# Startup zeroing: the memsets behind the scatter-buffer clear and the hidden buffer, their semaphore, and the early Vector order

A Trainium2 kernel in raw Bass, reviewed for correctness before it was run.

## The reference

~~~python
import numpy as np
import jax
import jax.numpy as jnp
def _softmax(x, axis=-1):
    return jax.nn.softmax(x, axis=axis)
def _gelu(x):
    return jax.nn.gelu(x, approximate=True)
def _silu(x):
    return jax.nn.silu(x)
def _sigmoid(x):
    return jax.nn.sigmoid(x)
def _layernorm(x, axis=-1, eps=1e-05):
    m = jnp.mean(x, axis=axis, keepdims=True)
    v = jnp.var(x, axis=axis, keepdims=True)
    return (x - m) / jnp.sqrt(v + eps)
def _scatter_add(tgt, idx, src, axis=0):
    return tgt.at[idx].add(src)
def _segment_sum(src, seg, n):
    return jax.ops.segment_sum(src, seg, n)
kernel_name = 'mk_prb_d2_jaxref_r8_e9495f'
def setup_inputs(seed: int=0):
    np.random.seed(seed)
    _w = jnp.asarray
    def _L0_attn_setup():
        import jax, jax.numpy as jnp
        import numpy as np
        D = 128
        H = 16
        HD = D // H
        EPS = 1e-06
        def _rmsnorm(x, w):
            xf = x.astype(jnp.float32)
            var = jnp.mean(xf * xf, axis=-1, keepdims=True)
            return (w * (xf * jax.lax.rsqrt(var + EPS))).astype(x.dtype)
        key = jax.random.key(seed)
        ks = jax.random.split(key, 10)
        B, N = (2, 256)
        s = 0.02
        return {'x': jax.random.normal(ks[0], (B, N, D), jnp.float32), 'Wq': jax.random.normal(ks[1], (D, D + H), jnp.float32) * s, 'bq': jnp.zeros((D + H,), jnp.float32), 'Wk': jax.random.normal(ks[2], (D, D), jnp.float32) * s, 'bk': jnp.zeros((D,), jnp.float32), 'Wv': jax.random.normal(ks[3], (D, D), jnp.float32) * s, 'bv': jnp.zeros((D,), jnp.float32), 'Wo': jax.random.normal(ks[4], (D, D), jnp.float32) * s, 'bo': jnp.zeros((D,), jnp.float32), 'qn_w': jnp.ones((HD,), jnp.float32), 'kn_w': jnp.ones((HD,), jnp.float32)}
    _L0_attn_in = _L0_attn_setup()
    def _L0_ffn_setup():
        import jax, jax.numpy as jnp
        import numpy as np
        B, S, D = (2, 256, 128)
        E, K, F = (16, 2, 64)
        FS = 128
        key = jax.random.key(seed)
        ks = jax.random.split(key, 8)
        def w(k, shape, fan_in):
            return jax.random.normal(k, shape, jnp.float32) / np.sqrt(fan_in).astype(np.float32)
        return {'x': jax.random.normal(ks[0], (B, S, D), jnp.float32), 'Wr': w(ks[1], (D, E), D), 'Wg': w(ks[2], (E, D, F), D), 'Wu': w(ks[3], (E, D, F), D), 'Wd': w(ks[4], (E, F, D), F), 'Sg': w(ks[5], (D, FS), D), 'Su': w(ks[6], (D, FS), D), 'Sd': w(ks[7], (FS, D), FS)}
    _L0_ffn_in = _L0_ffn_setup()
    def _L1_attn_setup():
        import jax, jax.numpy as jnp
        import numpy as np
        NUM_HEADS = 16
        key = jax.random.key(seed)
        kx, kq, kk, kv = jax.random.split(key, 4)
        N, S, D = (2, 512, 128)
        scale = 1.0 / np.sqrt(D)
        x = jax.random.normal(kx, (N, S, D), dtype=jnp.float32)
        Wq = jax.random.normal(kq, (D, D), dtype=jnp.float32) * scale
        Wk = jax.random.normal(kk, (D, D), dtype=jnp.float32) * scale
        Wv = jax.random.normal(kv, (D, D), dtype=jnp.float32) * scale
        return {'x': x, 'Wq': Wq, 'Wk': Wk, 'Wv': Wv}
    _L1_attn_in = _L1_attn_setup()
    def _L1_ffn_setup():
        import jax, jax.numpy as jnp
        import numpy as np
        E = 8
        TOPK = 2
        def _moe_forward(x, Wg, W1, W2, W3):
            B, S, D = x.shape
            xt = x.reshape(-1, D)
            T = xt.shape[0]
            logits = xt @ Wg.T
            scores = jax.nn.softmax(logits, axis=-1)
            w, idx = jax.lax.top_k(scores, TOPK)
            w = w / (w.sum(axis=-1, keepdims=True) + 1e-20)
            cw = jnp.zeros((T, E), xt.dtype).at[jnp.arange(T)[:, None], idx].add(w)
            h = jax.nn.silu(jnp.einsum('td,ehd->teh', xt, W1)) * jnp.einsum('td,ehd->teh', xt, W3)
            out = jnp.einsum('teh,edh->ted', h, W2)
            y = jnp.einsum('te,ted->td', cw, out)
            return y.reshape(B, S, D)
        key = jax.random.key(seed)
        k0, k1, k2, k3, k4 = jax.random.split(key, 5)
        B, S, D, H = (1, 256, 128, 352)
        scale = 0.02
        x = jax.random.normal(k0, (B, S, D), jnp.float32)
        Wg = jax.random.normal(k1, (E, D), jnp.float32) * scale
        W1 = jax.random.normal(k2, (E, H, D), jnp.float32) * scale
        W2 = jax.random.normal(k3, (E, D, H), jnp.float32) * scale
        W3 = jax.random.normal(k4, (E, H, D), jnp.float32) * scale
        return {'x': x, 'Wg': Wg, 'W1': W1, 'W2': W2, 'W3': W3}
    _L1_ffn_in = _L1_ffn_setup()
    _d = {'L0_attn_x': _L0_attn_in['x'], 'L0_attn_Wq': _L0_attn_in['Wq'], 'L0_attn_bq': _L0_attn_in['bq'], 'L0_attn_Wk': _L0_attn_in['Wk'], 'L0_attn_bk': _L0_attn_in['bk'], 'L0_attn_Wv': _L0_attn_in['Wv'], 'L0_attn_bv': _L0_attn_in['bv'], 'L0_attn_Wo': _L0_attn_in['Wo'], 'L0_attn_bo': _L0_attn_in['bo'], 'L0_attn_qn_w': _L0_attn_in['qn_w'], 'L0_attn_kn_w': _L0_attn_in['kn_w'], 'L0_ffn_Wr': _L0_ffn_in['Wr'], 'L0_ffn_Wg': _L0_ffn_in['Wg'], 'L0_ffn_Wu': _L0_ffn_in['Wu'], 'L0_ffn_Wd': _L0_ffn_in['Wd'], 'L0_ffn_Sg': _L0_ffn_in['Sg'], 'L0_ffn_Su': _L0_ffn_in['Su'], 'L0_ffn_Sd': _L0_ffn_in['Sd'], 'L1_attn_Wq': _L1_attn_in['Wq'], 'L1_attn_Wk': _L1_attn_in['Wk'], 'L1_attn_Wv': _L1_attn_in['Wv'], 'L1_ffn_Wg': _L1_ffn_in['Wg'], 'L1_ffn_W1': _L1_ffn_in['W1'], 'L1_ffn_W2': _L1_ffn_in['W2'], 'L1_ffn_W3': _L1_ffn_in['W3']}
    _x0 = _d['L0_attn_x']
    _d['L0_attn_x'] = jax.random.normal(jax.random.fold_in(jax.random.key(seed), 1), (4, 512, 128), dtype=_x0.dtype)
    del _x0
    return _d
def reference(L0_attn_x, L0_attn_Wq, L0_attn_bq, L0_attn_Wk, L0_attn_bk, L0_attn_Wv, L0_attn_bv, L0_attn_Wo, L0_attn_bo, L0_attn_qn_w, L0_attn_kn_w, L0_ffn_Wr, L0_ffn_Wg, L0_ffn_Wu, L0_ffn_Wd, L0_ffn_Sg, L0_ffn_Su, L0_ffn_Sd, L1_attn_Wq, L1_attn_Wk, L1_attn_Wv, L1_ffn_Wg, L1_ffn_W1, L1_ffn_W2, L1_ffn_W3):
    def _L0_attn_ref(x, Wq, bq, Wk, bk, Wv, bv, Wo, bo, qn_w, kn_w):
        import jax, jax.numpy as jnp
        import numpy as np
        D = 128
        H = 16
        HD = D // H
        EPS = 1e-06
        def _rmsnorm(x, w):
            xf = x.astype(jnp.float32)
            var = jnp.mean(xf * xf, axis=-1, keepdims=True)
            return (w * (xf * jax.lax.rsqrt(var + EPS))).astype(x.dtype)
        B, N, _ = x.shape
        qg = x @ Wq + bq
        Q, gate = (qg[..., :D], qg[..., D:])
        K = x @ Wk + bk
        V = x @ Wv + bv
        Q = Q.reshape(B, N, H, HD).transpose(0, 2, 1, 3)
        K = K.reshape(B, N, H, HD).transpose(0, 2, 1, 3)
        V = V.reshape(B, N, H, HD).transpose(0, 2, 1, 3)
        Q = _rmsnorm(Q, qn_w)
        K = _rmsnorm(K, kn_w)
        scores = jnp.einsum('bhqd,bhkd->bhqk', Q, K) / jnp.sqrt(jnp.float32(HD))
        attn = jax.nn.softmax(scores.astype(jnp.float32), axis=-1).astype(Q.dtype)
        out = jnp.einsum('bhqk,bhkd->bhqd', attn, V)
        out = out.transpose(0, 2, 1, 3)
        out = out * jax.nn.sigmoid(gate)[..., None]
        out = out.reshape(B, N, D)
        return out @ Wo + bo
    def _L0_ffn_ref(x, Wr, Wg, Wu, Wd, Sg, Su, Sd):
        import jax, jax.numpy as jnp
        import numpy as np
        B, S, D = (2, 256, 128)
        E, K, F = (16, 2, 64)
        FS = 128
        b, s, d = x.shape
        T = b * s
        xf = x.reshape(T, d)
        shared = jax.nn.silu(xf @ Sg) * (xf @ Su) @ Sd
        probs = jax.nn.softmax(xf @ Wr, axis=-1)
        topk_p, topk_i = jax.lax.top_k(probs, K)
        n_exp = Wr.shape[1]
        cw = jnp.zeros((T, n_exp), x.dtype).at[jnp.arange(T)[:, None], topk_i].add(topk_p)
        def step(acc, ew):
            wg, wu, wd, c = ew
            y = jax.nn.silu(xf @ wg) * (xf @ wu) @ wd
            return (acc + y * c[:, None], None)
        routed, _ = jax.lax.scan(step, jnp.zeros_like(xf), (Wg, Wu, Wd, cw.T))
        return (routed + shared).reshape(b, s, d)
    def _L1_attn_ref(x, Wq, Wk, Wv):
        import jax, jax.numpy as jnp
        import numpy as np
        NUM_HEADS = 16
        N, S, D = x.shape
        H = NUM_HEADS
        hd = D // H
        q = (x @ Wq.T).reshape(N, S, H, hd).transpose(0, 2, 1, 3)
        k = (x @ Wk.T).reshape(N, S, H, hd).transpose(0, 2, 1, 3)
        v = (x @ Wv.T).reshape(N, S, H, hd).transpose(0, 2, 1, 3)
        energy = jnp.einsum('nhqd,nhkd->nhqk', q, k)
        attn = jax.nn.softmax(energy / jnp.sqrt(jnp.float32(hd)), axis=3)
        out = jnp.einsum('nhql,nhld->nhqd', attn, v)
        return out.transpose(0, 2, 1, 3).reshape(N, S, D)
    def _L1_ffn_ref(x, Wg, W1, W2, W3):
        import jax, jax.numpy as jnp
        import numpy as np
        E = 8
        TOPK = 2
        def _moe_forward(x, Wg, W1, W2, W3):
            B, S, D = x.shape
            xt = x.reshape(-1, D)
            T = xt.shape[0]
            logits = xt @ Wg.T
            scores = jax.nn.softmax(logits, axis=-1)
            w, idx = jax.lax.top_k(scores, TOPK)
            w = w / (w.sum(axis=-1, keepdims=True) + 1e-20)
            cw = jnp.zeros((T, E), xt.dtype).at[jnp.arange(T)[:, None], idx].add(w)
            h = jax.nn.silu(jnp.einsum('td,ehd->teh', xt, W1)) * jnp.einsum('td,ehd->teh', xt, W3)
            out = jnp.einsum('teh,edh->ted', h, W2)
            y = jnp.einsum('te,ted->td', cw, out)
            return y.reshape(B, S, D)
        return _moe_forward(x, Wg, W1, W2, W3)
    x = L0_attn_x
    xn = _layernorm(x, axis=-1)
    x = x + _L0_attn_ref(xn, L0_attn_Wq, L0_attn_bq, L0_attn_Wk, L0_attn_bk, L0_attn_Wv, L0_attn_bv, L0_attn_Wo, L0_attn_bo, L0_attn_qn_w, L0_attn_kn_w) + _L0_ffn_ref(xn, L0_ffn_Wr, L0_ffn_Wg, L0_ffn_Wu, L0_ffn_Wd, L0_ffn_Sg, L0_ffn_Su, L0_ffn_Sd)
    xn = _layernorm(x, axis=-1)
    x = x + _L1_attn_ref(xn, L1_attn_Wq, L1_attn_Wk, L1_attn_Wv) + _L1_ffn_ref(xn, L1_ffn_Wg, L1_ffn_W1, L1_ffn_W2, L1_ffn_W3)
    return x
_drawn_inputs = setup_inputs
def setup_inputs(seed=0):
    import zlib
    import numpy as np
    out = dict(_drawn_inputs(seed))
    spreads = {'L0_attn_bq': (0.0, 0.8),
     'L0_attn_bk': (0.0, 0.8),
     'L0_attn_bv': (0.0, 0.653),
     'L0_attn_bo': (0.0, 0.1),
     'L0_attn_qn_w': (1.0, 0.6),
     'L0_attn_kn_w': (1.0, 0.6)}
    factors = {'L0_attn_Wq': 8.0,
     'L0_attn_Wk': 8.0,
     'L0_attn_Wv': 8.0,
     'L0_attn_Wo': 5.08,
     'L1_ffn_Wg': 8.0,
     'L1_ffn_W1': 8.0,
     'L1_ffn_W2': 8.0,
     'L1_ffn_W3': 8.0,
     'L1_attn_Wq': 2.84,
     'L1_attn_Wk': 2.796}
    for name, (base, spread) in spreads.items():
        noise = np.random.default_rng([zlib.crc32(name.encode()), seed]).standard_normal(out[name].shape)
        drawn = base * np.exp(spread * noise) if base else spread * noise
        out[name] = jnp.asarray(drawn.astype(out[name].dtype))
    for name, factor in factors.items():
        out[name] = (out[name] * factor).astype(out[name].dtype)
    return out
~~~

## The kernel before

This version passed the check below.

Parts that the change does not touch are left out, as marked.

~~~python
import concourse.bass as bass
from concourse import mybir
from contextlib import ExitStack
import struct
F32 = mybir.dt.float32
BF16 = mybir.dt.bfloat16
I32 = mybir.dt.int32
ACT = mybir.ActivationFunctionType
ALU = mybir.AluOpType
AXIS = mybir.AxisListType
B, N, D = 4, 512, 128
H, HD = 16, 8
P = 128
J = N // P
T = B * J
G, HG = 4, 4
FULL = G // 2
VPAIR = 3 * (HD + 1)
VROW = H // 2 * VPAIR + 16
STACK = 9 * HD
MAXROWS = 3
SLOTS = 7
BANK = 512
HIDS = 5
PROBS = 4
PER = 2
PAIRS = J // PER
LN_EPS = 1e-5
CONSTS = 2
RMS_EPS = 1e-6
SCALE = float(HD) ** -0.5
TWO_ONES = struct.unpack("<f", b"\x80\x3f\x80\x3f")[0]
NOT_THERE = -1.0
TAKEN = -2.0
TR = T // 2
E = (16, 8)
Q = (8, 6)
NB = (32, 24)
WORK = (31, 23)
CHUNKS = (1, 3)
ROWS = ((P,), (P, P, 96))
WROW = (256, 2 * 352 + 3 * P)
WBUF = (24, 6)
VGW = (160, 136)
def seq(A):
    return A % B
def blocks_of(l, q):
    return range(4 * q, min(4 * q + 4, WORK[l]))
def groups_before(r, q, n):
    line = [(r2, q2) for r2 in range(4) for q2 in range(Q[r2 // 2])]
# ... lines 51 to 60 left out
AT_WORK = {('XT', 0): 33}
FILLS = {"AT", "DN", "E", "GG", "GU", "M", "NT", "OT", "OY", "QK", "QV", "RK",
         "SD", "SG", "SU", "UU", "VG", "XG", "XT"}
ORDER = {
    "PE": """
XT QV4 SU SG XT SG QK2 QV4 RK M5 QK M2 SD XT M QK M2 SU M5 XT M6 NT QV M QV M3 SD M QV2 M E M E M2 E M E4 M2
E3 PV E M NT M2 E2 M E M E M E M PV E2 M QK E3 QK M E M3 QV M2 E2 QV M E3 M3 PV M4 NT M E3 M2 E M2 QV M2 E PV
E2 M E M2 E QV E2 M2 E2 AT NT E M2 E M PV E M E M E2 M2 E M E M XG M E2 M E GU M E M E XG E3 PV M E NT E3 XG E
RK M E2 PV GU E SG M E2 M PV M2 DN GU E SU AT E DN M E M OT M E M E OY E QK M XG M3 E M GU E M E2 DN PV NT M
E2 M E SU M3 QK M E XG M4 PV M E M E SG E M2 E2 XG GU E M3 DN SD M E M E GU E M PV M NT M E XG DN E XG E M3 GU
E M2 GU M E2 SD XG M DN M2 E M E2 DN E4 M3 PV E2 M2 NT GU M2 DN E2 M2 E PV E M XG M E2 M E2 M GU M E M2 E AT
E3 M2 PV NT E2 M3 E2 M E XG E2 PV M E M2 E M GU E2 M E2 M2 PV M2 E M E4 DN AT E4 M PV E NT M E M E OT M2 XG M3
E2 DN GU M3 XT M2 PV M3 E QK OY E M XG M E3 M2 E DN M2 E QK E3 M GU E2 PV NT M2 E M E M DN E M XG VG E M5 PV M
E2 XT AT M E QK E2 VG M E VG NT VG E M2 E3 M DN M2 E M2 E XG E M E2 GU E PV E RK E3 M E M GU M2 E PV E2 XG M
E2 M QK M2 NT M E GU DN E M2 E M PV M E M3 E2 M2 PV M E2 M2 E2 M2 E DN M E M DN NT M E M3 E M E M PV M E2 M E
M E AT E3 M4 OT M E3 PV NT M E3 M2 E3 M E M PV E2 M2 E2 OY E M2 E3 M E PV E M E M4 XG E3 M GG2 UU E M2 E UU NT
E2 M UU GG AT E PV E2 M E DN E M E PV E M2 E XG M E2 M E XT M2 E4 PV E M2 E2 M2 QK E GG UU M GG2 NT E PV QK AT
UU E2 OT M UU VG E M E M OY DN E M E M VG E M3 E M PV M E2 M2 XT E M E M E M XG2 E VG M2 NT E M2 E VG GG2 UU
M2 GG E UU M E UU PV E M DN M2 E2 M3 QK E M E M E M QK E M E2 M2 RK E2 PV NT E2 M3 E M5 GG UU2 M GG M E PV E
M2 E M2 GG E M UU M XG M E2 M2 E NT E DN M2 E2 M E M2 E M E PV E M E M E2 M2 E2 M E3 M2 PV M2 E2 M NT UU GG2
UU GG UU E M2 E XG M3 E M DN E2 AT E3 PV M E2 M4 E4 PV M GG UU GG NT M UU GG M UU E M E2 M E M E M E DN E M2
E2 M E PV M AT E XG M E2 M2 E2 M PV E2 M E M3 E M E M3 GG NT GG E UU GG E UU2 E2 PV E DN E M3 E M E M E2 M PV
E2 M XG E M E M E M E PV M E NT E2 M E M2 E M GG M UU2 GG UU E2 GG M PV XG E2 M E M DN M E M2 E4 M3 AT E M E M
E NT PV E M E2 M2 E M4 PV M4 UU GG2 UU E GG E M UU E NT M E M E2 XG E2 DN E M E4 M2 E PV E M2 E2 M PV E2 M3 E
XG M E GG2 UU M UU M3 E GG UU M2 E M E NT M AT E2 DN M E2 M E M E2 PV M E M E3 M E M2 E2 PV E2 M4 E M E UU GG2
UU GG UU E M NT M2 E3 M E M XG DN M E M4 E M PV M2 E3 PV M E M E2 M GG M UU E GG M AT E M2 GG NT UU M2 E2 PV M
E M UU E2 M4 E M2 E PV E M5 DN M E3 M3 E4 AT E2 M NT PV M E2 M E M E M2 E M4 E2 PV E M E M E2 M E M E M2 E2 NT
E M E3 M E M E PV E M2 E M E M E5 PV NT E9 PV AT E9 PV E7 PV2 AT
""",
    "ACT": """
XN XT XN XT SH2 HI2 MI2 SU SG2 RT XN SS XT XN QK SU QK HI XT NT HI E GS E9 SS E NT E10 QK E QK E2 HI E3 NT E5
PO E7 GS NT HI E9 XG E2 RT E2 GU E3 XG E NT E7 XG E SS E GU SG E PO DN E SU E DN E OT GU E3 XG E QK E GU E2 DN
NT E3 QK E SU E2 XG E2 SG XG GU E DN E3 GU HI E NT E XG E2 XG DN E GU2 XG E DN E5 DN E2 HI E2 NT E PO E2 GU DN
E XG E7 GU E3 NT E6 XG E5 GU E GS E PO E4 DN E6 NT E OT E XG E XN DN E XT GU QK E GS E XG E3 HI E2 DN QK E4 NT
E2 GU E2 XG DN E XN PO XT E3 HI E2 QK NT E6 DN E RT E XG E GU E7 GU E4 XG E2 QK NT E GU DN E9 DN E PO DN E NT
E10 OT E2 HI NT E18 XG E PO E GG2 E UU E2 NT UU HI E GG E UU E4 XN E DN E3 XG E4 XT E6 GG QK UU GG E NT E HI
GG PO UU OT E UU E QK E2 DN E4 HI XN E4 XT E XG E NT E GG E GG UU E RT GG UU E UU E XG DN E5 QK E4 QK E2 NT E2
GG UU E GG E2 PO UU GG E UU XG E4 NT DN E14 UU NT GG2 E2 UU GG UU E4 XG E4 DN E5 PO E GG UU GG UU NT GG UU E3
HI E7 DN E4 XG E HI E5 GG E UU GG E NT UU GG UU E3 DN E8 PO E XG E2 NT E4 GG UU E UU GG UU E GG E XG E3 DN E10
NT E2 GG UU GG E UU GG E UU NT E4 XG E4 PO E8 DN E2 GG2 UU XG UU E2 GG UU E NT E3 DN E14 PO GG E UU GG UU E GG
UU NT E5 XG DN E7 GG E UU E GG NT E2 GG UU E2 UU E5 PO DN E7 NT E16 NT E15 PO NT E25 PO
""",
    "DVE": """
LN XV CS LN QQ2 SJ QQ SJ QQ SJ NH SJ NH QV4 RE2 PT2 GA2 HAND QV4 RT RW LN SL SS LN NM M17 SW M QV M2 QV M3 SD
M QV M3 QV M5 SS M GS M5 NM SD M9 QV M4 QV M7 QV M7 QV M3 RT AT M12 RW GA M SL M SS M NM GA M3 GA AT GS HAND
M4 OY GA M6 SW M GA M13 GA M3 GA M2 SD GA M9 GA SD M GA M11 GA M8 AT GA M4 HAND M8 GA M4 YC M AT LN GS M13 GA
M OY M6 YC M2 LN M5 GA VG M5 AT M2 VG M VG2 M3 RT M4 RW M GA SL M3 GA M8 GA M HAND M19 GS M3 AT M8 SW M4 OY M9
GA M YC GA LN GA AT M13 YC GA2 HAND M2 AT M GA VG M OY M LN M7 VG M5 VG M VG M3 GA RT M GA M2 GA RW M12 SL M9
GA2 M6 GA M4 SW M15 GA M GA2 M5 HAND M AT M6 GA M GA M GA M8 AT M10 GA M GA M GA M12 HAND XA M GA M3 GA M GA
YC M8 AT M13 GA2 M GA HAND M4 YC M8 GA2 M4 GA M3 AT M4 XA M10 GA3 M17 GA M AT GA M6 GA M15 AT M23 XA YC AT YC
AT XA
""",
    "POOL": """
LN2 SX4 VS SQ LN GA SC2 BO LN SC2 GA MP BO SC PT2 SQ BO MP SC BO SC2 MP2 PT2 MP SQ GA SC2 GA3 SC MP SC4 GA2 SC
MP GA3 PT GA MP GA PT MP YG4 MP GA YG LN YG2 GA YG MP GA PT LN GA MP PT GA SC MP SC2 GA SC GA SC MP SC3 MP PT
YG4 MP GA3 LN YG4 PT MP GA PT GA2 LN PT MP GA3 MP SC GA MP GA2 SC3 MP SC GA3 SC3 MP GA3 MP GA3 YG2 PT MP YG2
GA3 YG2 MP YG PT MP GA3 YG GA2 MP GA MP GA3 MP GA3 MP YG MP YG3 MP YG4
""",
    "SP": """
ZERO PW RF2 WL2 ZERO NT WL2 RF WL2 PW WL NT RF WL2 RF XL WL XL WL NT WL2 RF NT WL3 XL WL2 XL NT WL3 RF PW XL
YS WL2 YS RF XL WL2 NT WL4 XL YS WL2 XL YS WL RF XL WL NT WL2 YS XL WL2 YS WL2 YS NT RF XL YS WL4 XL NT WL2 RF
WL PW WL XL RF WL NT YS WL3 XL WL2 YS WL RF NT WL XL YS WL YS XL WL4 NT WL2 RF YS PW NT RF YS RF YS WL NT WL2
YS XL NT RF WL2 XL2 WL NT RF WL2 YS XL PW NT WL RF WL4 NT XL RF YS WL RF WL3 NT PW WL RF YS NT WL3 XL WL YS NT
RF WL2 XL RF WL NT WL4 YS2 XL NT RF XL WL3 NT YS RF WL RF WL3 NT XL2 WL PW YS NT WL2 RF WL2 YS RF NT WL4 XL NT
RF WL RF YS OUT NT YS RF OUT YS NT3 OUT2
""",
}
SLOT = """
06152430615420361542036154204612463214061324046013624051413250154315240312405132450132541265023645213604561032651032
64521405326014215364021534620154035610243516204315246105342015320412360541635402654014261534621356423165401360524610
52461053421035246035246301243615306154206153420163540631524631203124503621540634210653024153241063541025630415634015
26340152603124056312450612465301264350162356014236540126315406125046123564120534162053124053160235106253062415306241
# ... lines 133 to 141 left out
SHARED = (0, 1, 3, 2)
PART_OF = {("DVE", "PT"): slice(0, 2), ("POOL", "PT"): slice(2, None), ("DVE", "SS"): slice(1, None),
           ("ACT", "SS"): slice(1, None), ("DVE", "NM"): slice(1, None), ("ACT", "QK"): slice(2, None)}
def stages_of(kind):
    if kind in ("SG", "SU", "SD"):
        seqs = SHARED
    elif kind in ("QV", "SS", "NM", "GS", "BO", "OT", "OY"):
        seqs = range(B)
    elif kind in ("VG", "XA"):
        seqs = range(B, 2 * B)
    else:
        seqs = range(2 * B)
    rounds = range(2) if kind in ("ZERO", "GU") else range(2, 4) if kind in ("GG", "UU") else range(4)
    if kind in ("XT", "LN", "XN", "HAND", "PW", "SS", "NM", "GS", "BO", "SG", "SU", "SD", "OT", "OY", "XA"):
        return [(kind, A) for A in seqs]
    if kind == "SQ":
        return [(kind, A) for A in range(1, B)]
    if kind == "QV":
        return [(kind, A, j) for A in seqs for j in range(J)]
    if kind in ("QQ", "SX", "SJ"):
        return [(kind, j) for j in range(J)]
    if kind in ("RE", "MI", "SH", "NH"):
        return [(kind, half) for half in range(2)]
    if kind in ("CS", "VS", "XV"):
        return [(kind, 0)]
    if kind in ("VG", "QK", "HI", "PT"):
        return [(kind, A, a) for A in seqs for a in range(2)]
    if kind == "M":
        return [(kind, A, g, u) for A in seqs for g in range(G) for u in range(HG * J)]
    if kind == "E":
        return [(kind, A, g, j, a) for A in seqs for g in range(G) for j in range(J) for a in range(HG)]
    if kind == "PV":
        return [(kind, A, g, p) for A in seqs for g in range(G) for p in range(PAIRS)]
    if kind in ("RF", "MP", "NT"):
        return [(kind, A, g) for A in seqs for g in range(G)]
    if kind in ("PO", "AT"):
        return [(kind, A, f) for A in seqs for f in range(FULL)]
    if kind == "OUT":
        return [(kind, s) for s in range(B)]
    if kind in ("ZERO", "RT", "RW", "RK", "SL", "SW"):
        return [(kind, r) for r in rounds]
    if kind in ("SC", "YG"):
        return [(kind, r, k) for r in rounds for k in range(TR)]
    if kind == "YC":
        return [(kind, r, h) for r in rounds for h in range(2)]
    if kind == "WL":
# ... lines 188 to 192 left out
def order_of(engine, gated):
    order, left = [], {"GA": [("GA", *stage) for stage in gated]}
    for word in ORDER[engine].split():
        kind = word.rstrip("0123456789")
# ... lines 197 to 201 left out
        for _ in range(int(word[len(kind):] or 1)):
            order.append(queue.pop(0))
    assert not any(left[kind] for kind in left if kind != "GA" or engine in ("DVE", "POOL")), left
    return order
class Plan:
# ... lines 207 to 221 left out
    def down_of(self, n):
        kind, *rest = self.gated_stages[n]
        return {"SG": ("SD", *rest), "GU": ("DN", *rest), "GG": ("DN", *rest[:2])}[kind]
def both_layers(nc, hbm):
    plan = Plan()
    with ExitStack() as ctx:
        def sb(name, shape, dt=F32):
            return ctx.enter_context(nc.sbuf_tensor(name, shape, dt))
        def sem(name):
            return ctx.enter_context(nc.semaphore(name))
# ... lines 232 to 275 left out
        mxT = sb("mxT", [MAXROWS * HG * J, 2, P], BF16)
        probsT = sb("probsT", [P, PROBS, HG, N])
        pv_sb = sb("pv_sb", [P, 2, N])
        inv = sb("inv", [P, J, 2, HG])
# ... lines 280 to 310 left out
        up = sb("up", [P, 2, N])
        hid = sb("hid", [P, HIDS, N])
        ys = sb("ys", [P, 2, J, D])
        yg = sb("yg", [P, 2, J, D])
        slot = [ctx.enter_context(nc.psum_tensor(f"slot{k}", [P, BANK], F32)) for k in range(SLOTS)]
        pv_ps = ctx.enter_context(nc.psum_tensor("pv_ps", [P, BANK], F32))
        full = [sem(f"full{k}") for k in range(SLOTS)]
        free = [sem(f"free{k}") for k in range(SLOTS)]
        x_in = sem("x_in")
        x1_in = sem("x1_in")
        x_rest_in = sem("x_rest_in")
# ... lines 322 to 325 left out
        zeros_set = sem("zeros_set")
        consts_set = sem("consts_set")
        casts_set = sem("casts_set")
        hid_set = sem("hid_set")
# ... lines 330 to 387 left out
        def _(sp):
            x_tiles = hbm["x"].rearrange("(t p) d -> p t d", p=P)
            sp.dma_start(x[:, 0:J], x_tiles[:, 0:J]).then_inc(x_in, 16)
            sp.dma_start(ident[:], hbm["ident"]).then_inc(ident_in, 16)
            sp.dma_start(w_tok[:], hbm["w_tok"]).then_inc(first_in, 16)
# ... lines 393 to 403 left out
            for stage in plan.orders["SP"]:
                kind = stage[0]
                if kind == "ZERO":
                    r = stage[1]
                    if r == 0:
                        sp.wait_ge(consts_set, CONSTS)
                    sp.dma_start(hbm[f"xs{r}"].rearrange("(p c n) d -> p c (n d)", p=P, c=2),
                                 probsT[:, 0].rearrange("p h t -> p (h t)").unsqueeze(1).broadcast_to([P, 2, HG * N]))\
                      .then_inc(zeroed[r], 16)
                elif kind == "PW":
                    A = stage[1]
# ... lines 415 to 476 left out
        def _(pe):
            pe.wait_ge(zeros_set, 1)
            for stage in plan.orders["PE"]:
# ... lines 480 to 487 left out
                if kind == "XT":
                    A = stage[1]
# ... lines 490 to 525 left out
                elif kind in ("SG", "SU"):
                    A = stage[1]
# ... lines 528 to 532 left out
                elif kind == "SD":
                    A = stage[1]
# ... lines 535 to 618 left out
                elif kind == "PV":
# ... lines 620 to 624 left out
                    for j in range(PER * p, PER * p + PER):
# ... lines 626 to 628 left out
                        for a in range(HG):
                            last = nc.tensor.matmul(pv_ps[a * 32:(a + 1) * 32, 0:N], v_of(A, j, g * HG + a),
                                                    probsT[:, k % PROBS, a, :], start=(g % 2 == 0 and j == 0),
                                                    stop=(g % 2 == 1 and j == J - 1), skip_group_check=True)
                    last.then_inc(p_used, 1)
                elif kind == "AT":
                    A, f = stage[1:]
                    pe.wait_ge(pv_out, A * FULL + f + 1)
# ... lines 637 to 639 left out
                elif kind == "OT":
                    A = stage[1]
                    pe.wait_ge(*emptied(("AT", A, FULL - 1)))
                    for j in range(J):
                        last = nc.tensor.transpose(ps[:, j * P:(j + 1) * P], att[:, j, :], ident[:])
                    last.then_inc(slot_full, 1)
                elif kind == "OY":
                    A = stage[1]
# ... lines 648 to 653 left out
        def _(sc):
            sc.wait_ge(early_set, 2)
            nc.scalar.activation(warm[:], zeros[:], ACT.Sqrt)
            for stage in plan.orders["ACT"]:
# ... lines 658 to 661 left out
                if kind == "XN":
                    A = stage[1]
                    sc.wait_ge(rstd_done, A + 1)
                    if A >= B and A % 2 == 0:
                        sc.wait_ge(scattered[(A - B) // 2], 2 * TR * 16)
# ... lines 667 to 671 left out
                elif kind == "XT":
                    A = stage[1]
# ... lines 674 to 694 left out
                elif kind == "SS":
                    A = stage[1]
# ... lines 697 to 711 left out
                elif kind == "GS":
                    A = stage[1]
                    sc.wait_ge(*emptied(("QV", A, J - 1)))
                    nc.scalar.activation(gate[:, tiles(A), :], vgl[:, tiles(A), D:D + H], ACT.Tanh, scale=0.5)\
                        .then_inc(gate_done, 1)
                elif kind == "RT":
                    r = stage[1]
                    l = r // 2
# ... lines 720 to 764 left out
                elif kind == "E":
# ... lines 766 to 769 left out
                        sc.wait_ge(zeroed[0], 16)
                        sc.wait_ge(zeroed[1], 16)
                    if a == 0 and k >= PROBS:
                        sc.wait_ge(p_used, (k - PROBS) // PER + 1)
                    nc.scalar.activation(probsT[:, k % PROBS, a, :], ps[:, 0:N], ACT.Exp, scale=SCALE).then_inc(slot_free, 1)
                elif kind == "PO":
                    A, f = stage[1:]
                    sc.wait_ge(p_used, (A * G + 2 * f + 2) * PAIRS)
                    nc.scalar.activation(pv_sb[:, f % 2, :], pv_ps[:], ACT.Copy).then_inc(pv_out, 1)
                elif kind == "OT":
                    sc.wait_ge(*filled(stage))
                    nc.scalar.activation(attT[:], ps[:, 0:N], ACT.Copy).then_inc(slot_free, 1)
        @block.vector
        def _(ve):
            used = [0]
            def link(ins):
                used[0] += 1
                ins.then_inc(dve_chain, 1)
                ve.wait_ge(dve_chain, used[0])
            nc.vector.memset(minus_half[:], -0.5).then_inc(early_set, 1)
            nc.vector.memset(zeros[:], 0.0).then_inc(early_set, 1)
            ve.wait_ge(x_in, 16)
            for stage in plan.orders["DVE"]:
                kind = stage[0]
                if stage in plan.ring:
                    ps = slot[plan.ring[stage]]
                    slot_free = free[plan.ring[stage]]
                if kind == "LN":
                    A = stage[1]
                    if A == 1:
                        ve.wait_ge(x1_in, 16)
                    if A == 2:
                        ve.wait_ge(x_rest_in, 16)
                    if A >= B:
                        ve.wait_ge(*emptied(("OY", A - B)))
                        ve.wait_ge(yc_done, A - B + 1)
                    if A >= 1:
                        ve.wait_ge(rstd_done, A)
                    for j in range(J):
                        last = nc.vector.bn_stats(stats[:, j, :], x[:, J * seq(A) + j, :])
                    link(last)
                    for j in range(J):
                        last = nc.vector.bn_aggr(mv[:, j, :], stats[:, j, :])
                    link(last)
                    nc.vector.tensor_scalar(var_eps[:], mv[:, :, 1], LN_EPS, None, ALU.add).then_inc(var_done, 1)
                elif kind == "CS":
                    nc.vector.memset(probsT[:, 0], 0.0).then_inc(consts_set, 1)
                    nc.vector.memset(top2[:], NOT_THERE)
                    nc.vector.memset(ones_b[:], 1.0)
                    nc.vector.memset(no_carry[:], 0.0)
                    for l in range(2):
                        nc.vector.memset(mask[l][:, TR, :], 0.0)
                        nc.vector.memset(probs[l][:], NOT_THERE)
                    ve.wait_ge(ident_in, 16)
                    nc.vector.tensor_copy(ident_b[:], ident[:]).then_inc(casts_set, 1)
                    ve.wait_ge(casts_set, 1)
                elif kind == "XV":
                    ve.wait_ge(rstd_done, 1)
                    for j in range(J // 2, J):
                        last = nc.vector.tensor_scalar(xn[:, j, :], x[:, j, :], rstd[:, j:j + 1], shift[:, j:j + 1],
                                                       ALU.mult, ALU.add)
                    last.then_inc(xn_done, 1)
                elif kind == "QQ":
                    j = stage[1]
                    if j == 0:
                        ve.wait_ge(first_in, 48)
                    ve.wait_ge(*filled(("QV", 0, j)))
                    nc.vector.tensor_tensor(qk_tok[:, 2 * j * D:2 * (j + 1) * D], slot[plan.ring["QV", 0, j]][:, 0:2 * D],
                                            bias_tok[:, 0:2 * D], ALU.add).then_inc(qq_done, 1)
                elif kind == "QV":
                    A, j = stage[1:]
                    if A == 0:
# ... lines 842 to 846 left out
                    nc.vector.tensor_tensor(vgl[:, J * seq(A) + j, :], ps[:, 2 * D:2 * D + VGW[0]],
                                            bias_tok[:, 2 * D:2 * D + VGW[0]], ALU.add).then_inc(slot_free, 1)
                elif kind == "VG":
                    A, half = stage[1:]
                    ve.wait_ge(*filled(stage))
                    t0 = J * seq(A) + 2 * half
                    nc.vector.tensor_copy(vgl[:, t0:t0 + 2, 0:VGW[1]],
                                          ps[:, 0:2 * VGW[1]].rearrange("p (b w) -> p b w", b=2)).then_inc(slot_free, 1)
                elif kind == "SJ":
                    j = stage[1]
                    ve.wait_ge(sx_done, j + 1)
# ... lines 858 to 860 left out
                    if j % 2 == 1:
                        last.then_inc(ms_done, 1)
                elif kind == "NH":
                    h = stage[1]
                    ve.wait_ge(rms_done, h + 1)
# ... lines 866 to 882 left out
                elif kind == "SS":
                    A = stage[1]
# ... lines 885 to 887 left out
                elif kind == "NM":
                    A = stage[1]
# ... lines 890 to 894 left out
                elif kind == "GS":
                    A = stage[1]
                    ve.wait_ge(gate_done, A + 1)
                    link(nc.vector.tensor_scalar(gate_sig[:, tiles(A), :], gate[:, tiles(A), :], 1.0, 0.5,
                                                 ALU.add, ALU.mult))
                elif kind == "GA":
                    source = stage[1:]
                    n = plan.gated[source]
# ... lines 903 to 908 left out
                elif kind == "SD":
                    A = stage[1]
# ... lines 911 to 914 left out
                elif kind == "OY":
                    A = stage[1]
                    ve.wait_ge(*filled(stage))
                    ve.wait_ge(*emptied(("SD", A)))
                    if plan.before(("YC", A // 2, A % 2), stage):
                        ve.wait_ge(yc_done, A + 1)
                    xs = x[:, tiles(A), :].rearrange("p t d -> p (t d)")
                    nc.vector.tensor_tensor(xs, xs, ps[:, 0:N], ALU.add).then_inc(slot_free, 1)
                elif kind == "XA":
                    A = stage[1]
                    ve.wait_ge(*emptied(("AT", A, FULL - 1)))
                    if plan.before(("YC", A // 2, A % 2), stage):
                        ve.wait_ge(yc_done, A + 1)
                    nc.vector.tensor_tensor(x[:, tiles(A), :], x[:, tiles(A), :], att[:], ALU.add).then_inc(xa_done, 1)
                elif kind == "YC":
                    r, h = stage[1:]
                    A = 2 * r + h
                    ve.wait_ge(yg_in[r], 2 * J * (h + 1) * 16)
                    if A < B:
                        ve.wait_ge(*emptied(("SD", A)))
                        if plan.before(("OY", A), stage):
                            ve.wait_ge(*emptied(("OY", A)))
                    elif plan.before(("XA", A), stage):
                        ve.wait_ge(xa_done, A - B + 1)
                    for ab in range(2):
# ... lines 940 to 949 left out
                elif kind == "HAND":
                    A = stage[1]
                    if A < B:
                        ve.wait_ge(*emptied(("QV", A, J - 1)))
                    else:
                        ve.wait_ge(*emptied(("VG", A, 0)))
                        ve.wait_ge(*emptied(("VG", A, 1)))
                    if A >= 2:
                        ve.wait_ge(p_used, (A - 1) * G * PAIRS)
# ... lines 959 to 965 left out
                    last.then_inc(v_done, 1)
                elif kind == "RT":
                    r = stage[1]
                    l, half = r // 2, r % 2
# ... lines 970 to 972 left out
                    for A in (2 * r, 2 * r + 1):
                        if l == 0:
                            ve.wait_ge(*emptied(("QV", A, J - 1)))
                        else:
                            ve.wait_ge(*emptied(("VG", A, 0)))
                            ve.wait_ge(*emptied(("VG", A, 1)))
                    lo = VGW[l] - E[l]
                    logits = vgl[:, half * TR:(half + 1) * TR, lo:lo + E[l]]
                    link(nc.vector.tensor_reduce(lmax[:], logits, AXIS.X, ALU.max))
                    nc.vector.tensor_tensor(rl[:, :, 0:E[l]], logits, lmax[:].unsqueeze(2).broadcast_to([P, TR, E[l]]),
                                            ALU.subtract).then_inc(logits_done, 1)
                elif kind == "RW":
                    r = stage[1]
                    l = r // 2
# ... lines 987 to 1000 left out
                    nc.vector.tensor_scalar(mask[l][:, 0:TR, :], marked[l][:, :, 0:e], taken, None, ALU.is_lt)\
                        .then_inc(mask_done, 1)
                elif kind == "SL":
                    r = stage[1]
                    l = r // 2
# ... lines 1006 to 1025 left out
                    nc.vector.tensor_copy(index[r][:], place_ab[:]).then_inc(index_done, 1)
                elif kind == "SW":
                    r = stage[1]
                    l = r // 2
# ... lines 1030 to 1045 left out
                elif kind == "M":
                    A, g, u = stage[1:]
                    ve.wait_ge(*filled(stage))
                    nc.vector.tensor_reduce(mx[:, g, u // J, u % J:u % J + 1], ps[:, 0:N], AXIS.X, ALU.max)\
                        .then_inc(slot_free, 1)
                elif kind == "AT":
                    A, f = stage[1:]
                    ve.wait_ge(*filled(stage))
# ... lines 1054 to 1058 left out
                    if A * FULL + f >= 1:
                        ve.wait_ge(*emptied(("AT", (A * FULL + f - 1) // FULL, (f - 1) % FULL)))
                    src = ps[:, 0:N].rearrange("p (j h c) -> p j h c", j=J, h=HG)
                    sums = src[:, :, :, 0:2 * (HD + 1)].rearrange("p j h (s c) -> p j s h c", s=2)[:, :, :, :, HD]
# ... lines 1063 to 1074 left out
                    last.then_inc(slot_free, 1)
        @block.gpsimd
        def _(gp):
            used = [0]
            def link(ins):
                used[0] += 1
                ins.then_inc(pool_chain, 1)
                gp.wait_ge(pool_chain, used[0])
            nc.gpsimd.memset(zeros_b[:].bitcast(F32), 0.0).then_inc(zeros_set, 1)
            gp.wait_ge(zeros_set, 1)
            link(nc.gpsimd.memset(k_stack[64:96].rearrange("p h t -> p (h t)").bitcast(F32), TWO_ONES))
            link(nc.gpsimd.memset(mx_parts[:, :, MAXROWS:].rearrange("p g a h j -> p g (a h j)"), 0.0))
            gp.wait_ge(early_set, 2)
            for stage in plan.orders["POOL"]:
                kind = stage[0]
                if kind == "LN":
                    A = stage[1]
                    gp.wait_ge(var_done, A + 1)
                    if A >= 1:
                        gp.wait_ge(xn_done, A + 1)
                    link(nc.gpsimd.tensor_tensor(rstd[:], var_eps[:], minus_half[:].broadcast_to([P, J]), ALU.pow))
                    link(nc.gpsimd.tensor_tensor(shift[:], mv[:, :, 0], rstd[:], ALU.mult))
                    nc.gpsimd.tensor_scalar(shift[:], shift[:], -1.0, None, ALU.mult).then_inc(rstd_done, 1)
                    if A == 0:
                        gp.wait_ge(rstd_done, 1)
                        nc.gpsimd.memset(hid[64:P], 0.0).then_inc(consts_set, 1)
                        gp.wait_ge(consts_set, CONSTS)
                elif kind == "VS":
                    nc.gpsimd.memset(v[:], 0.0).then_inc(v_set, 1)
                    gp.wait_ge(v_set, 1)
                    for s in range(2):
                        c0 = 2 * s * (HD + 1) + HD
                        nc.gpsimd.memset(v[:, :, :, 0:H // 2 * VPAIR].rearrange("p a j (x c) -> p (a j) x c", c=VPAIR)
                                         [:, :, :, c0:c0 + 1], 1.0).then_inc(v_set, 1)
                elif kind == "SX":
                    j = stage[1]
                    gp.wait_ge(qq_done, j + 1)
                    of_tile = qk_tok[:, 2 * j * D:2 * (j + 1) * D]
                    nc.gpsimd.tensor_tensor(squares[:].rearrange("p a t -> p (a t)")[:, 2 * j * D:2 * (j + 1) * D],
                                            of_tile, of_tile, ALU.mult).then_inc(sx_done, 1)
                elif kind == "BO":
                    A = stage[1]
                    gp.wait_ge(xn_done, A + 2)
                    if A == 0:
                        gp.wait_ge(loaded, 112)
                    nc.gpsimd.tensor_tensor(x[:, tiles(A), :], x[:, tiles(A), :],
                                            bias_out[:].unsqueeze(1).broadcast_to([P, J, D]), ALU.add).then_inc(bo_done, 1)
                elif kind == "SQ":
                    A = stage[1]
                    for j in range(J):
                        gp.wait_ge(*emptied(("QV", A, j)))
                    if A >= 1:
                        gp.wait_ge(parts_done, 2 * A)
                    nc.gpsimd.tensor_tensor(squares[:].rearrange("p a t -> p (a t)"), qk_tok[:], qk_tok[:], ALU.mult)\
                        .then_inc(sq_done, 1)
                elif kind == "PT":
                    A, a = stage[1:]
                    gp.wait_ge(hi_done, 2 * A + a + 1)
                    link(nc.gpsimd.tensor_tensor(rest[:, a], qk[:, a], parts[:, a, 0], ALU.subtract))
                    link(nc.gpsimd.tensor_tensor(parts[:, a, 1], qk[:, a], parts[:, a, 0], ALU.subtract))
                    nc.gpsimd.tensor_tensor(parts[:, a, 2], rest[:, a], parts[:, a, 1], ALU.subtract)\
                        .then_inc(parts_done, 1)
                elif kind == "SC":
                    r, k = stage[1:]
                    if k == 0:
                        gp.wait_ge(zeroed[r % 2], 16)
                        gp.wait_ge(index_done, r + 1)
                    for ab in range(2):
                        gp.indirect_dma_start(hbm[f"xs{r % 2}"], bass.IndirectOffsetOnAxis(ap=index[r][:, ab, k:k + 1], axis=0),
                                              xn[:, (r % 2) * TR + k, :], None).then_inc(scattered[r], 16)
                elif kind == "YG":
                    r, k = stage[1:]
                    h, j = k // J, k % J
                    if k == 0:
                        for part in range(2):
                            gp.wait_ge(ys_out[r][part], 16 * (Q[r // 2] // 2))
                    if j == 0 and 2 * r + h >= 1:
                        gp.wait_ge(yc_done, 2 * r + h)
                    for ab in range(2):
                        gp.indirect_dma_start(yg[:, ab, j, :], None, hbm[f"ys{r}"],
                                              bass.IndirectOffsetOnAxis(ap=index[r][:, ab, k:k + 1], axis=0))\
                          .then_inc(yg_in[r], 16)
                elif kind == "GA":
                    source = stage[1:]
                    n = plan.gated[source]
                    rows = {"SG": P, "GU": 64, "GG": ROWS[1][source[3]] if source[0] == "GG" else 0}[source[0]]
                    gp.wait_ge(*emptied(source))
                    if source[0] != "GU":
                        gp.wait_ge(*emptied(({"SG": "SU", "GG": "UU"}[source[0]], *source[1:])))
                    if n >= HIDS:
                        gp.wait_ge(*filled(plan.down_of(n - HIDS)))
                    nc.gpsimd.tensor_tensor(hid[0:rows, n % HIDS, :], th[0:rows, n % 2, :], up[0:rows, n % 2, :], ALU.mult)\
                        .then_inc(h_done, 1)
                elif kind == "MP":
                    A, g = stage[1:]
                    for u in range(HG * J):
                        gp.wait_ge(*emptied(("M", A, g, u)))
                    hi, mid, lo = (mx_parts[:, g, a] for a in range(MAXROWS))
                    link(nc.gpsimd.tensor_scalar(mx_neg[:], mx[:, g], -1.0, None, ALU.mult))
                    link(nc.gpsimd.tensor_copy(hi, mx_neg[:]))
                    link(nc.gpsimd.tensor_tensor(mx_rest[:], mx_neg[:], hi, ALU.subtract))
                    link(nc.gpsimd.tensor_copy(mid, mx_rest[:]))
                    nc.gpsimd.tensor_tensor(lo, mx_rest[:], mid, ALU.subtract).then_inc(mxp_done, 1)
def kernel(**inputs):
    import numpy as np
# ... lines 1180 to 1214 left out
    for name, z in arrays.items():
        z = np.ascontiguousarray(z)
        given[f"in_{name}"] = z
        hbm[name] = nc.dram_tensor(f"in_{name}", z.shape, mybir.dt.from_np(z.dtype), kind="ExternalInput").ap()
    hbm["parts"] = nc.dram_tensor("parts_hbm", (2 * B, 2, 3, P, N), BF16, kind="Internal").ap()
    for r in range(4):
        if r < 2:
            hbm[f"xs{r}"] = nc.dram_tensor(f"xs{r}_hbm", (NB[0] * P, D), F32, kind="Internal").ap()
        hbm[f"ys{r}"] = nc.dram_tensor(f"ys{r}_hbm", (WORK[r // 2] * P, D), F32, kind="Internal").ap()
    hbm["out"] = nc.dram_tensor("out", (B, N, D), F32, kind="ExternalOutput").ap()
# ... lines 1225 to 1228 left out
~~~

## The change

The clear of the HBM scatter buffers should start as early as possible, so the zeros in `probsT[:, 0]` become a stage of their own, `CZ`, at the head of the Vector order, and the wait for `x` moves into the first layernorm. The remaining constants in `CS` go behind the second layernorm. The memset of the upper half of `hid` leaves the layernorm critical path on GpSimd and joins the one-time setup of `v`, so `consts_set` counts only the Vector memset and `CONSTS` becomes 1.

~~~diff
--- before.py
+++ after.py
@@ -25,9 +25,9 @@
 PROBS = 4
 PER = 2
 PAIRS = J // PER
 LN_EPS = 1e-5
-CONSTS = 2
+CONSTS = 1
 RMS_EPS = 1e-6
 SCALE = float(HD) ** -0.5
 TWO_ONES = struct.unpack("<f", b"\x80\x3f\x80\x3f")[0]
 NOT_THERE = -1.0
@@ -100,16 +100,16 @@
 NT E2 GG UU GG E UU GG E UU NT E4 XG E4 PO E8 DN E2 GG2 UU XG UU E2 GG UU E NT E3 DN E14 PO GG E UU GG UU E GG
 UU NT E5 XG DN E7 GG E UU E GG NT E2 GG UU E2 UU E5 PO DN E7 NT E16 NT E15 PO NT E25 PO
 """,
     "DVE": """
-LN XV CS LN QQ2 SJ QQ SJ QQ SJ NH SJ NH QV4 RE2 PT2 GA2 HAND QV4 RT RW LN SL SS LN NM M17 SW M QV M2 QV M3 SD
-M QV M3 QV M5 SS M GS M5 NM SD M9 QV M4 QV M7 QV M7 QV M3 RT AT M12 RW GA M SL M SS M NM GA M3 GA AT GS HAND
-M4 OY GA M6 SW M GA M13 GA M3 GA M2 SD GA M9 GA SD M GA M11 GA M8 AT GA M4 HAND M8 GA M4 YC M AT LN GS M13 GA
-M OY M6 YC M2 LN M5 GA VG M5 AT M2 VG M VG2 M3 RT M4 RW M GA SL M3 GA M8 GA M HAND M19 GS M3 AT M8 SW M4 OY M9
-GA M YC GA LN GA AT M13 YC GA2 HAND M2 AT M GA VG M OY M LN M7 VG M5 VG M VG M3 GA RT M GA M2 GA RW M12 SL M9
-GA2 M6 GA M4 SW M15 GA M GA2 M5 HAND M AT M6 GA M GA M GA M8 AT M10 GA M GA M GA M12 HAND XA M GA M3 GA M GA
-YC M8 AT M13 GA2 M GA HAND M4 YC M8 GA2 M4 GA M3 AT M4 XA M10 GA3 M17 GA M AT GA M6 GA M15 AT M23 XA YC AT YC
-AT XA
+CZ LN XV LN CS QQ2 SJ QQ SJ QQ SJ NH SJ NH QV4 RE2 PT2 GA2 HAND QV4 RT RW LN SL SS LN NM M17 SW M QV M2 QV M3
+SD M QV M3 QV M5 SS M GS M5 NM SD M9 QV M4 QV M7 QV M7 QV M3 RT AT M12 RW GA M SL M SS M NM GA M3 GA AT GS
+HAND M4 OY GA M6 SW M GA M13 GA M3 GA M2 SD GA M9 GA SD M GA M11 GA M8 AT GA M4 HAND M8 GA M4 YC M AT LN GS
+M13 GA M OY M6 YC M2 LN M5 GA VG M5 AT M2 VG M VG2 M3 RT M4 RW M GA SL M3 GA M8 GA M HAND M19 GS M3 AT M8 SW
+M4 OY M9 GA M YC GA LN GA AT M13 YC GA2 HAND M2 AT M GA VG M OY M LN M7 VG M5 VG M VG M3 GA RT M GA M2 GA RW
+M12 SL M9 GA2 M6 GA M4 SW M15 GA M GA2 M5 HAND M AT M6 GA M GA M GA M8 AT M10 GA M GA M GA M12 HAND XA M GA M3
+GA M GA YC M8 AT M13 GA2 M GA HAND M4 YC M8 GA2 M4 GA M3 AT M4 XA M10 GA3 M17 GA M AT GA M6 GA M15 AT M23 XA
+YC AT YC AT XA
 """,
     "POOL": """
 LN2 SX4 VS SQ LN GA SC2 BO LN SC2 GA MP BO SC PT2 SQ BO MP SC BO SC2 MP2 PT2 MP SQ GA SC2 GA3 SC MP SC4 GA2 SC
 MP GA3 PT GA MP GA PT MP YG4 MP GA YG LN YG2 GA YG MP GA PT LN GA MP PT GA SC MP SC2 GA SC GA SC MP SC3 MP PT
@@ -161,9 +161,9 @@
     if kind in ("QQ", "SX", "SJ"):
         return [(kind, j) for j in range(J)]
     if kind in ("RE", "MI", "SH", "NH"):
         return [(kind, half) for half in range(2)]
-    if kind in ("CS", "VS", "XV"):
+    if kind in ("CZ", "CS", "VS", "XV"):
         return [(kind, 0)]
     if kind in ("VG", "QK", "HI", "PT"):
         return [(kind, A, a) for A in seqs for a in range(2)]
     if kind == "M":
@@ -787,16 +787,17 @@
                 ins.then_inc(dve_chain, 1)
                 ve.wait_ge(dve_chain, used[0])
             nc.vector.memset(minus_half[:], -0.5).then_inc(early_set, 1)
             nc.vector.memset(zeros[:], 0.0).then_inc(early_set, 1)
-            ve.wait_ge(x_in, 16)
             for stage in plan.orders["DVE"]:
                 kind = stage[0]
                 if stage in plan.ring:
                     ps = slot[plan.ring[stage]]
                     slot_free = free[plan.ring[stage]]
                 if kind == "LN":
                     A = stage[1]
+                    if A == 0:
+                        ve.wait_ge(x_in, 16)
                     if A == 1:
                         ve.wait_ge(x1_in, 16)
                     if A == 2:
                         ve.wait_ge(x_rest_in, 16)
@@ -811,10 +812,11 @@
                     for j in range(J):
                         last = nc.vector.bn_aggr(mv[:, j, :], stats[:, j, :])
                     link(last)
                     nc.vector.tensor_scalar(var_eps[:], mv[:, :, 1], LN_EPS, None, ALU.add).then_inc(var_done, 1)
+                elif kind == "CZ":
+                    nc.vector.memset(probsT[:, 0], 0.0).then_inc(consts_set, 1)
                 elif kind == "CS":
-                    nc.vector.memset(probsT[:, 0], 0.0).then_inc(consts_set, 1)
                     nc.vector.memset(top2[:], NOT_THERE)
                     nc.vector.memset(ones_b[:], 1.0)
                     nc.vector.memset(no_carry[:], 0.0)
                     for l in range(2):
@@ -1094,13 +1096,10 @@
                         gp.wait_ge(xn_done, A + 1)
                     link(nc.gpsimd.tensor_tensor(rstd[:], var_eps[:], minus_half[:].broadcast_to([P, J]), ALU.pow))
                     link(nc.gpsimd.tensor_tensor(shift[:], mv[:, :, 0], rstd[:], ALU.mult))
                     nc.gpsimd.tensor_scalar(shift[:], shift[:], -1.0, None, ALU.mult).then_inc(rstd_done, 1)
-                    if A == 0:
-                        gp.wait_ge(rstd_done, 1)
-                        nc.gpsimd.memset(hid[64:P], 0.0).then_inc(consts_set, 1)
-                        gp.wait_ge(consts_set, CONSTS)
                 elif kind == "VS":
+                    nc.gpsimd.memset(hid[64:P], 0.0)
                     nc.gpsimd.memset(v[:], 0.0).then_inc(v_set, 1)
                     gp.wait_ge(v_set, 1)
                     for s in range(2):
                         c0 = 2 * s * (HD + 1) + HD
~~~

## The check

The check is the build for the chip, then a run in the instruction-level simulator with its race detector on. The run must end, and the outputs must be finite and agree with the reference within bounds. The ways it can end:

A. it passes
B. a data race: two accesses to the same memory (SBUF, PSUM or DRAM) that nothing orders, a PSUM bank conflict among them
C. a semaphore race: a wait that different increments can meet, or an increment or clear that is not ordered with a wait and can change what the wait sees
D. deadlock or hang: instructions wait on each other for ever, whether the build finds the cycle, the simulator stops, or the run times out
E. NaN or inf turns up in an output or on the way
F. wrong values: finite, but they differ from the reference by more than the check allows
G. a read of memory that was never written or still holds another tile's data, or an access out of bounds
H. the build refuses the kernel: no space, an operand or instruction that the hardware rules do not allow, or a check of the builder such as low-precision accumulation
I. the chip stops the program with an error

## The review, before the run

**`hid[64:P]`, the place that deserves the least trust.** The memset no longer has an increment of its own. It now stands in `VS`, behind `SX4`, so the Vector waits on `sx_done` no longer cover it. If Vector wrote `hid`, its early `GA2` would race with it.

The `GA` counts settle who writes. There are 56 gated stages: 4 `SG`, 16 `GU` and 36 `GG`. The POOL string holds 8+12+21+15 = 56 `GA`. The new DVE string holds 2+3+10+5+9+13+14 = 56. Each engine therefore runs every gated stage. The Pool half waits for `emptied(source)` and then writes `hid[0:rows, n % HIDS, :]` from `th` and `up`. The Vector half must be the step before that, which leaves Pool as the only writer of `hid`.

On Pool, `VS` precedes the first `GA` (`LN2 SX4 VS SQ LN GA`). After the `hid` memset come `memset(v[:], 0.0).then_inc(v_set, 1)` and `gp.wait_ge(v_set, 1)`. The `v` memset covers all 128 partitions. Each Q7 core takes its instructions in order, so the `v` memset's completion implies that of the `hid` memset.

`CS` uses the same idiom on Vector: unmarked memsets, then one `casts_set` increment and wait. Pool has no earlier example of an unmarked instruction, so a small race risk remains. PE gets `hid` through `h_done`, which Pool raises after that wait. All five slots are zeroed before any `DN` can read rows 64 and up.

**`consts_set`.** There is one increment, in `CZ`, and SP waits for `CONSTS` = 1. The second increment and Pool's own wait are both gone. The shared constant keeps any hidden use consistent. Nothing ambiguous can meet the wait.

**`probsT[:, 0]`.** `CZ` writes it, SP reads it in both `ZERO` stages after the wait, and ACT's first `E` waits for `zeroed[0]` and `zeroed[1]` at 16. The order is closed.

**Order that SP loses.** SP used to be ordered behind Pool's startup through `consts_set` at 2. Pool's memsets of `k_stack[64:96]` and `mx_parts` could matter, because `STACK` = 72 overlaps rows 64 to 71 of `k_stack`. The SP order starts `ZERO PW RF2`, and `PW` ships the parts, so it has to follow `PT`. For sequence 0 `PT` is on Vector (`slice(0, 2)`), behind `SJ`, which waits for `sx_done`. Pool's `SX` follows both linked memsets, so the order survives.

**Pool's lost waits in `LN`.** `LN(1)` overwrites `rstd` and `shift` only after `xn_done` reaches 2. Those increments come from readers that waited for `rstd_done` 1. Later layernorms already relied on this.

**Vector reorder.** `CZ` does not touch `x`. `LN(0)` now waits for `x_in`, and `XV` is behind `rstd_done` 1. `LN(1)` waits for `x1_in` and `rstd_done` 1, which protects `mv` and `var_eps` from Pool's reads. `CS` still precedes `RT`, `RW` and `SL`, and of these `RW` and `SL` need its constants. Neither wait of `LN(1)` depends on `casts_set` or on PE, so moving `CS` closes no cycle.

**Order strings.** The rest of the DVE string is only rewrapped. Stage counts are unchanged, and `CZ` is registered in `stages_of` with one stage. It fills no ring slot, so `SLOT` is unaffected.

**Shapes and numerics.** Both memsets keep their shapes and values, and no arithmetic changes.

A 89%, B 5%, C 1%, D 2%, E 0.5%, F 0.5%, G 1%, H 1%, I 0%.

Forecast: A

## The result

The version failed with a data race.

~~~text
RaceCondition: Serialization hazard (Pool instruction with Q7 core 4 writing SBUF partitions 64-79 then Pool instruction with Q7 core 0 writing SBUF partitions 64-79): the earlier instruction is Pool instruction #18 and engine Pool is only synchronized with Pool instructions through #16 when the current instruction issues; two Q7 cores both reading, or both writing, the same 16 SBUF partitions at the same time can corrupt data and hang the Pool engine (seen on trn2 hardware). Make the Pool engine wait for the earlier instruction's completion before it issues the current one.
Earlier instruction:
I-10718 :  PL TensorTensor wait:S[qq_done]>=4 out=[dt.float32@rest_set+768:[[1024, 128], [1, 256]]] in=[dt.float32@qk_tok_set+768:[[1024, 128], [1, 256]], dt.float32@qk_tok_set+768:[[1024, 128], [1, 256]]] op=AluOpType.mult  update:S[sx_done]++1
Current instruction:
I-10719 :  PL Memset out=[dt.float32@hid_set+163840:[[2560, 64], [1, 2560]]] mode=Const constant=0 
~~~

## The repair

A later version passed the same check. Against the failing version:

~~~diff
--- before.py
+++ after.py
@@ -1092,19 +1092,19 @@
                 if kind == "LN":
                     A = stage[1]
                     gp.wait_ge(var_done, A + 1)
                     if A >= 1:
                         gp.wait_ge(xn_done, A + 1)
                     link(nc.gpsimd.tensor_tensor(rstd[:], var_eps[:], minus_half[:].broadcast_to([P, J]), ALU.pow))
                     link(nc.gpsimd.tensor_tensor(shift[:], mv[:, :, 0], rstd[:], ALU.mult))
                     nc.gpsimd.tensor_scalar(shift[:], shift[:], -1.0, None, ALU.mult).then_inc(rstd_done, 1)
                 elif kind == "VS":
-                    nc.gpsimd.memset(hid[64:P], 0.0)
+                    nc.gpsimd.memset(hid[:], 0.0)
                     nc.gpsimd.memset(v[:], 0.0).then_inc(v_set, 1)
                     gp.wait_ge(v_set, 1)
                     for s in range(2):
                         c0 = 2 * s * (HD + 1) + HD
                         nc.gpsimd.memset(v[:, :, :, 0:H // 2 * VPAIR].rearrange("p a j (x c) -> p (a j) x c", c=VPAIR)
                                          [:, :, :, c0:c0 + 1], 1.0).then_inc(v_set, 1)
                 elif kind == "SX":
                     j = stage[1]
                     gp.wait_ge(qq_done, j + 1)
~~~

## Why

**The lines.** The change moved the `hid` memset on GpSimd out of `LN` and dropped the waits around it. It used to stand between `gp.wait_ge(rstd_done, 1)` and `gp.wait_ge(consts_set, CONSTS)`. It now stands first in `VS` as `nc.gpsimd.memset(hid[64:P], 0.0)`, directly behind `SX4` in `LN2 SX4 VS`, with no wait before it. It has no increment of its own.

**Which core does what.** GpSimd is eight Q7 cores of 16 partitions each. The memset's output is `hid_set+163840:[[2560, 64], [1, 2560]]`. One row of `hid` is 5 * 512 = 2560 elements, so 163840 is partition 64, and the instruction covers 64 partitions from there. The tool says that core 0 writes partitions 64-79 in it, so cores are counted from the instruction's first partition. In an instruction over all 128 partitions, the same message gives partitions 64-79 to core 4.

**The order of events.** The earlier instruction waits for `S[qq_done]>=4` and writes at element 768 = 2 * 3 * 128, so it is `SX` with j = 3. It covers 128 partitions, and core 4 writes 64-79. Core 0 can finish its share of that `SX` and start the memset while core 4 is still busy. Two cores then write the same 16 partitions at once. The tensors differ (`rest_set` and `hid_set`); the conflict is over partitions and not over bytes.

**Why "through #16".** On Vector, `QQ2 SJ QQ SJ QQ` runs as QQ0, QQ1, SJ0, QQ2, SJ1, QQ3. SJ1 waits for `sx_done` at 2, so `qq_done` at 4 proves that SX0 and SX1 are done, but not SX2 or SX3. If the four `SX` have consecutive numbers, #18 is SX3 and #16 is SX1, which agrees with the message.

**A second exposure.** Behind the memset comes `nc.gpsimd.memset(v[:], 0.0).then_inc(v_set, 1)` over all partitions, again with no wait between. Core 4 could reach partitions 64-79 of `v` while core 0 is still in `hid`. The run stopped earlier, so no report shows this pair; it is an inference (not run). A wait placed only before the `hid` memset would leave it open.

**The repair.** It changes one line: `hid[64:P]` becomes `hid[:]`. The memset now starts at partition 0 and covers all 128, so core k writes the same 16 partitions as in `SX` before it and in the `v` memset after it. Each core takes its own instructions in order, so neither boundary needs a wait for this hazard. This is a cure, because two cores no longer share partitions. The repaired version passed.

The added zeros in rows 0 to 63 do no harm in the printed code. The printed write there, `GA` on Pool, writes `hid[0:rows, n % HIDS, :]` and comes behind `VS`.

**What has nothing to do with it.** `CZ`, `CONSTS = 1`, the later `CS`, the moved `x_in` wait and the rewrapped Vector order stay as they were in the version that passed. The evidence does not settle what the wider memset costs in time.

## On a chip

The tool says that two Q7 cores writing the same 16 partitions at once "can corrupt data and hang the Pool engine (seen on trn2 hardware)", so the fault would be real and not only a checker's objection. The GPSIMD Engine Reference of the Trainium skill supports the overlap: a core starts its next instruction without waiting for the other cores. How often it would strike in this kernel is not shown.

## The review in hindsight

The review picked the right memset as the place of least trust, but asked only who writes and reads the bytes of `hid`. The step where the review stopped short is "Each Q7 core takes its instructions in order, so the `v` memset's completion implies that of the `hid` memset." It settles completion and leaves out overlap: nobody asked which core handles partition 64 when an instruction starts there, or what the other cores are still doing.

Taking "the same idiom on Vector" as support carried a habit over from an engine that is not eight separate cores. "Both memsets keep their shapes and values" closed the shape question, though the start at partition 64 is what matters once the neighbours change. The section on lost waits checked `rstd` and `shift` only, and not what those waits had done for the memset.

The earlier code gave a cue. Two Pool memsets start at partition 64, `k_stack[64:96]` and `hid[64:P]`, and each had a wait directly before and after it. The unfenced Pool neighbours, `SX` and the `v` memset, cover all partitions. The sentence "a small race risk remains" pointed the right way but got only 5%.

## What to carry to other kernels

When a GpSimd instruction moves or loses a wait, note the start partitions of its operands and those of the Pool instructions before and after it that no wait proving the earlier one's completion separates from it. Here, starting the memset at partition 0 like its neighbours put each core back on its own partitions. Data dependences between Pool instructions still have to be checked separately.
